# A change to a kernel

A Trainium2 kernel in raw Bass. Each change is traced through the code before it is run; then its result is given, and at the end why.

## The inputs

The reference program's inputs, by name, type and shape:

~~~text
x: float32 [4, 1024, 256]
ctx_1024: float32 [4, 64, 256]
L0_attn_W_qkv: float32 [256, 768]
L0_attn_b_qkv: float32 [768]
L0_attn_W_out: float32 [256, 256]
L0_attn_b_out: float32 [256]
L0_xattn_Wq: float32 [256, 256]
L0_xattn_bq: float32 [256]
L0_xattn_Wk: float32 [256, 256]
L0_xattn_bk: float32 [256]
L0_xattn_Wv: float32 [256, 256]
L0_xattn_bv: float32 [256]
L0_xattn_Wo: float32 [256, 256]
L0_xattn_bo: float32 [256]
L0_ffn_W_fc: float32 [1024, 256]
L0_ffn_ln_w: float32 [1024]
L0_ffn_ln_b: float32 [1024]
L0_ffn_W_proj: float32 [256, 1024]
~~~

## The kernel

This version passes the check below. Parts that the changes do not touch are left out, as marked.

~~~python
from contextlib import ExitStack
import concourse.bass as bass
from concourse import mybir
F32 = mybir.dt.float32
BF16 = mybir.dt.bfloat16
F32R = mybir.dt.float32r
ALU = mybir.AluOpType
ACT = mybir.ActivationFunctionType
AX = mybir.AxisListType
P = 128
B, S, E = 4, 1024, 256
H, D = 16, 16
CTX = 64
F = 1024
T = B * S
CH = 512
NCH = T // CH
BLK = CH // P
KT = E // P
HG = 4
NG = H // HG
GROUPS = B * NG
KB = S // P
QC = S // CH
MSLOTS = 66
UNITS = QC * KB
MAXT = UNITS * 4
SLOTS_Q = (0, 0, 1, 1, 0, 2)
SLOTS_K = (0, 1, 0, 1, 2, 0)
STACK = len(SLOTS_Q) * D
ROWS = STACK + 3
GROUP_LOADS = 16 * (2 * len(SLOTS_Q) + 1)
HT = F // P
PAIRS = H // 2
LN_EPS = 1e-5
ABS_EPS = 1e-6
X_T2, X_Q2, X_S, X_PT, X_PV, X_O2, X_OUT, X_T3 = 0, 2, (4, 12), (8, 16), 20, 22, (24, 25), 26
X_TILES = 28
X_BEFORE = [sum(i % 4 == r for i in X_OUT) for r in range(4)]
C_LOADS = 16 * (2 * KT + 7 + 9)
O_WRITES = 16 * (HG + 1)
PREP_STEPS = 2 + 2 * B + 2 + 4 + 2
SQ = QC * CH * H // P
def max_slot(t):
    return t + (t >= 8) + (t >= 40)
M_SLOTS = (41, 8)
def is_score(i):
    return any(s <= i < s + BLK for s in X_S)
def frees_before(i):
    return sum(1 for j in range(i % 4, i, 4) if not is_score(j))
X_USES = [frees_before(X_TILES + (r - X_TILES) % 4) for r in range(4)]
def free_count(c, i):
    return c * X_USES[i % 4] + frees_before(i) + X_BEFORE[i % 4]
def done_count(c, i):
    missing = sum(j <= i for j in X_OUT) if isinstance(c, int) and c == NCH - 1 else 0
    return X_TILES * c + i + 1 + len(X_OUT) - missing
def x1_count(c, k):
    r = X_OUT[k] % 4
    return c * X_USES[r] + X_BEFORE[r]
def build(nc, x, ctxT, wqkv, bqk, bv, wout, bout, wqT, bq2, wkT, bk2, wvT, bv2, woT, bo2,
          wfcT, lnw, lnb, wpT, ident_in, head_mask_in, half_mask_in, out):
    qk_scratch = nc.dram_tensor("qk_scratch", (3, 2 * E, T), BF16, kind="Internal").ap()
    v_scratch = nc.dram_tensor("v_scratch", (B, NG, P, KB, P), F32, kind="Internal").ap()
    m_scratch = nc.dram_tensor("m_scratch", (2 * GROUPS, 3, HG, CH), BF16, kind="Internal").ap()
    o_scratch = nc.dram_tensor("o_scratch", (NCH, E, CH), F32, kind="Internal").ap()
    s_scratch = nc.dram_tensor("s_scratch", (B, H, QC, CH), F32, kind="Internal").ap()
    r_scratch = nc.dram_tensor("r_scratch", (B, H, QC, CH), F32, kind="Internal").ap()
# ... lines 68 to 70 left out
    with ctx:
        def sb(name, shape, dt=F32, where=ctx):
            return where.enter_context(nc.sbuf_tensor(name, shape, dt))
        def sem(name):
            return ctx.enter_context(nc.semaphore(name))
        ps = ctx.enter_context(nc.psum_tensor("ps", [P, 8, 512], F32))
        ident = sb("ident", [P, P])
        ident_b = sb("ident_b", [P, P], BF16)
        head_mask = sb("head_mask", [P, 8])
# ... lines 80 to 88 left out
        b_o2 = sb("b_o2", [P, E])
        ln_w = sb("ln_w", [P, HT])
        ln_b = sb("ln_b", [P, HT])
        w_out = sb("w_out", [P, KT, E])
        w_q2 = sb("w_q2", [P, KT, E])
        w_o2 = sb("w_o2", [P, KT, E])
        t_fc = sb("t_fc", [P, KT, F])
        t_p = sb("t_p", [P, HT, E])
        b_f = sb("b_f", [P, E])
        s_c = sb("s_c", [P, B, SQ])
# ... lines 99 to 109 left out
        w_fc = sb("w_fc", [P, KT, F], F32, ab)
        w_p = sb("w_p", [P, HT, E], F32, ab)
        w_qkv = sb("w_qkv", [P, KT, 3 * E], F32, ab)
        w_k2 = sb("w_k2", [P, KT, E], F32, ab)
# ... lines 114 to 141 left out
        x1_b = sb("x1_b", [P, BLK, E])
        x2 = sb("x2", [P, BLK, E])
        x2_f = sb("x2_f", [P, 2, BLK, E])
        xn_1 = sb("xn_1", [P, BLK, E])
        xn_2 = sb("xn_2", [P, BLK, E])
        xn2T = sb("xn2T", [P, KT, CH])
        xn3T = sb("xn3T", [P, 2, KT, CH])
        q2T = sb("q2T", [P, KT, CH])
        kcur = sb("kcur", [P, KT * 8 * CTX])
        vcur = sb("vcur", [P, PAIRS, 2 * D])
        nmx = sb("nmx", [P, 2, 8])
        pe_ = sb("pe_", [P, BLK, CH])
        pT = sb("pT", [P, 2, 4, CH])
        psum = sb("psum", [P, 2, 8])
        rsum = sb("rsum", [P, 2, 8])
        o2T = sb("o2T", [P, KT, CH])
        gl = sb("gl", [P, 2, F])
        fstats = sb("fstats", [P, 2, 2, 6])
        fmv = sb("fmv", [P, 2, 2])
        fveps = sb("fveps", [P, 2])
        frstd = sb("frstd", [P, 2])
        xhat = sb("xhat", [P, BLK, F])
        fT = sb("fT", [P, 2, 2, CH])
        xo = sb("xo", [P, BLK, E])
        a_weights = sem("a_weights")
        c_weights = sem("c_weights")
        const_set = sem("const_set")
        ident_b_set = sem("ident_b_set")
        ones_set = sem("ones_set")
        abs_summed = sem("abs_summed")
        x_loaded = sem("x_loaded")
        stats_done = sem("stats_done")
        mv_ready = sem("mv_ready")
        veps_done = sem("veps_done")
        rstd_ready = sem("rstd_ready")
        xn_ready = sem("xn_ready")
        tr_done = sem("tr_done")
        xT_copied = sem("xT_copied")
        v_mm_done = sem("v_mm_done")
        v_copied = sem("v_copied")
# ... lines 182 to 226 left out
        frstd_ready = sem("frstd_ready")
        xhat_done = sem("xhat_done")
        hT_done = sem("hT_done")
        xh_high = sem("xh_high")
        fh_ready = sem("fh_ready")
        ft_ready = sem("ft_ready")
        acc_done = sem("acc_done")
        out_added = sem("out_added")
        out_written = sem("out_written")
        block = ctx.enter_context(nc.Block())
        @block.sync
        def _(sp):
            for n, (t, d) in enumerate(((ident, ident_in), (w_qkv, wqkv.rearrange("(k p) n -> p k n", p=P)),
                                        (b_qk, bqk), (b_v, bv.partition_broadcast(P)))):
                sp.dma_start(t[:], d).then_inc(a_weights, 16)
# ... lines 242 to 252 left out
            def load_group(b, g):
                for slots, base, dst in ((SLOTS_Q, 0, Qs[g]), (SLOTS_K, E, Ks[g])):
                    for i, part in enumerate(slots):
                        rows = qk_scratch[part, base + g * HG * D:base + (g + 1) * HG * D, bass.ts(b, S)]
                        sp.dma_start(dst[i * D:(i + 1) * D, :, :],
                                     rows.rearrange("(j d) t -> d j t", d=D)).then_inc(group_loaded[g], 16)
                sp.dma_start(Vs[g][:], v_scratch[b, g]).then_inc(group_loaded[g], 16)
# ... lines 260 to 270 left out
            def m_rows(f, g, qc):
                sp.wait_ge(m_copied, f + 1)
                sp.dma_start(m_scratch[f].rearrange("s j (k q) -> (s j k) q", q=P), mt[:]).then_inc(m_written, 16)
                sp.wait_ge(m_written, 16 * (f + 1))
                sp.dma_start(Qs[g][STACK:ROWS, :, qc * CH:(qc + 1) * CH], m_scratch[f]).then_inc(m_loaded, 16)
            def sums(scratch, b):
                return scratch[b].rearrange("h c (s q) -> (h c s) q", q=SQ)
            def r_write(b):
                sp.dma_start(sums(r_scratch, b), s_c[:, b, :]).then_inc(r_written, 16)
            def o_write(G, b, g, qc):
                sp.wait_ge(o_copied, 2 * G + qc + 1)
                for j in range(HG):
                    rows = slice((g * HG + j) * D, (g * HG + j + 1) * D)
                    sp.dma_start(o_scratch[b * QC + qc, rows, :], ot[32 * j:32 * j + D, :]).then_inc(o_written, 16)
                sp.dma_start(s_scratch[b, g * HG:(g + 1) * HG, qc, :], ot[D:P:2 * D, :]).then_inc(o_written, 16)
            m_rows(0, 0, 0)
            def phase_b(b, last):
                for g in range(NG):
                    G = b * NG + g
# ... lines 290 to 305 left out
            def load_o(b, qc):
                sp.dma_start(on_raw[:], o_scratch[b * QC + qc].rearrange("(k p) t -> p k t", p=P)).then_inc(on_loaded, 16)
                for k in range(KT):
                    sp.dma_start(r_raw[:, k, :], r_scratch[b, k * 8:(k + 1) * 8, qc, None, :].broadcast_to([8, D, CH])
                                 ).then_inc(on_loaded, 16)
            def load_xc(c):
                sp.dma_start(x_in[:], x_v[c]).then_inc(xc_loaded, 16)
# ... lines 313 to 321 left out
            def write_out(c):
                sp.wait_ge(out_added, 2 * c + 2)
                sp.dma_start(out_v[c], xo[:]).then_inc(out_written, 16)
            def phase_c(c, b, qc, first=False, last=False):
                if not last:
                    sp.wait_ge(o_normed, c + 1)
                    load_o(b, qc)
                    sp.wait_ge(xb_ready, c + 1)
                    load_xc(c + 1)
                if not first:
                    write_out(c - 2)
# ... lines 333 to 346 left out
        def _(pool):
# ... lines 348 to 353 left out
            def make_rstd(n, par=0):
                pool.wait_ge(mv_ready, n + 1)
                pool.tensor_tensor(veps[:, par], mv[:, par, :, 1], eps[:], ALU.add).then_inc(veps_done, 1)
                pool.wait_ge(veps_done, n + 1)
                pool.tensor_tensor(rstd[:, par], veps[:, par], mhalf[:], ALU.pow).then_inc(rstd_ready, 1)
            def part3(c, m):
                pool.wait_ge(part2_done, 4 * c + m + 1)
                pool.tensor_tensor(parts[:, m, 2, :], rest[:, m % 2, :], parts[:, m, 1, :],
                                   ALU.subtract).then_inc(parts_ready, 1)
# ... lines 363 to 384 left out
            def f_rstd(c, blk):
                n = BLK * c + blk
                s = blk % 2
                pool.wait_ge(fmv_ready, n + 1)
                pool.tensor_tensor(fveps[:, s:s + 1], fmv[:, s, 1:2], eps[:, 0:1], ALU.add).then_inc(fveps_done, 1)
                pool.wait_ge(fveps_done, n + 1)
                pool.tensor_tensor(frstd[:, s:s + 1], fveps[:, s:s + 1], mhalf[:, 0:1], ALU.pow).then_inc(frstd_ready, 1)
            def x_plus_b(c):
                pool.wait_ge(xc_loaded, 16 * (c + 1))
                pool.tensor_tensor(x_b[:], x_in[:], b_out[:, None, :].broadcast_to([P, BLK, E]),
                                   ALU.add).then_inc(xb_ready, 1)
            def normalise(c):
                pool.wait_ge(on_loaded, 16 * (1 + KT) * (c + 1))
                pool.tensor_tensor(onT[:], on_raw[:], r_raw[:], ALU.mult).then_inc(o_normed, 1)
            def probabilities(c, m, blk):
                n = 8 * c + 4 * m + blk
                pool.wait_ge(rsum_done, n + 1)
                p = pe_[:, blk, :].rearrange("p (h t) -> p h t", h=8)
                pool.tensor_tensor(p, p, rsum[:, blk % 2, :, None].broadcast_to([P, 8, CTX]), ALU.mult).then_inc(p_ready, 1)
            def x1_plus_b(c):
                for k in range(2):
                    pool.wait_ge(x_free[X_OUT[k] % 4], x1_count(c, k))
                pool.tensor_tensor(x1_b[:], x1[:], b_o2[:, None, :].broadcast_to([P, BLK, E]),
                                   ALU.add).then_inc(x1b_ready, 1)
            def x2_plus_b(c, c_min):
                if c_min >= 2:
                    pool.wait_ge(out_added, 2 * (c - 1))
                for i in (X_O2, X_O2 + 1):
                    pool.wait_ge(x_free[i % 4], free_count(c, i) + 1)
                pool.tensor_tensor(x2_f[:, c_min % 2], x2[:], b_f[:, None, :].broadcast_to([P, BLK, E]),
                                   ALU.add).then_inc(x2_kept, 1)
            pool.wait_ge(c_weights, C_LOADS)
            pool.wait_ge(prep_done, PREP_STEPS)
            normalise(0)
            x_plus_b(0)
            make_rstd(NCH)
            def phase_c(c, c_min=2, last=False):
                def ffn(blk):
                    if c_min >= 1:
                        f_rstd(c - 1, blk)
                x1_plus_b(c)
                if not last:
                    x_plus_b(c + 1)
                    normalise(c + 1)
                for m in range(KT):
                    for blk in range(BLK):
                        probabilities(c, m, blk)
                ffn(0)
                ffn(1)
                make_rstd(NCH + 2 * c + 1, 1)
                ffn(2)
                ffn(3)
                if not last:
                    make_rstd(NCH + 2 * c + 2)
                x2_plus_b(c, c_min)
            phase_c(0, 0)
            phase_c(1, 1)
            with pool.Fori(1, B - 1) as b:
                phase_c(2 * b, 2)
                phase_c(2 * b + 1, 3)
            phase_c(NCH - 2, 2)
            phase_c(NCH - 1, 3, last=True)
            for blk in range(BLK):
                f_rstd(NCH - 1, blk)
        @block.scalar
        def _(act):
            for h in range(2):
                for k in range(KT):
# ... lines 453 to 460 left out
            act.wait_ge(a_weights, 16 * 4)
            act.activation(ident_b[:], ident[:], ACT.Copy).then_inc(ident_b_set, 1)
            def xT_copy(c, par):
                for k in range(KT):
                    act.wait_ge(tr_done, 2 * c + k + 1)
                    act.activation(xnT_a[:, par, k, :], ps[:, k, :], ACT.Copy).then_inc(xT_copied, 1)
            def part1(c, m):
                act.wait_ge(qk_mm_done, 4 * c + m + 1)
                if m == 0:
                    act.wait_ge(parts_written, 16 * 4 * c)
                act.activation(parts[:, m, 0, :], ps[:, 4 + m, :], ACT.Identity,
                               bias=b_qk[:, m:m + 1]).then_inc(part1_done, 1)
            def part2(c, m):
                act.wait_ge(rest_done, 4 * c + m + 1)
                act.activation(parts[:, m, 1, :], rest[:, m % 2, :], ACT.Copy).then_inc(part2_done, 1)
# ... lines 476 to 499 left out
            def m_copy(f, qc):
                act.wait_ge(m_transposed, f + 1)
                act.wait_ge(m_written, 16 * f)
                act.activation(mt[:], ps[:, 5 + M_SLOTS[qc] % 3, :].bitcast(BF16)[0:48, 0:P], ACT.Copy).then_inc(m_copied, 1)
            def exps(U, par):
                for h in range(2):
                    act.wait_ge(st_done, 2 * U + h + 1)
                    act.activation(prob[:, par, h].rearrange("p a q -> p (a q)"),
                                   ps[:, 2 * h:2 * h + 2, :].rearrange("p a q -> p (a q)"),
                                   ACT.Exp).then_inc(exp_done, 1)
# ... lines 510 to 512 left out
            def phase_b(b, last):
                for g in range(NG):
                    G = b * NG + g
                    end = last and g == NG - 1
                    for s in range(UNITS):
                        U = G * UNITS + s
# ... lines 519 to 522 left out
                        if not (end and s == UNITS - 1):
                            act.wait_ge(pv_done, U)
                            exps(U + 1, (s + 1) % 2)
                        if s % KB == KB - 1:
                            qc = s // KB
                            act.wait_ge(pv_done, U + 1)
                            act.wait_ge(o_written, O_WRITES * (2 * G + qc))
                            act.activation(ot[:], ps[:, 4, :], ACT.Copy).then_inc(o_copied, 1)
            phase_b(0, False)
            with act.Fori(1, B - 1) as b:
                phase_b(b, False)
            phase_b(B - 1, True)
            def x_ready(c, i):
                act.wait_ge(x_done, done_count(c, i))
            def x_copy(c, i, dst, done=None):
                x_ready(c, i)
                act.activation(dst, ps[:, i % 4, :], ACT.Copy).then_inc(done or x_free[i % 4], 1)
            def gelu(c, blk):
                act.wait_ge(fc_done, BLK * c + blk + 1)
                act.wait_ge(xhat_done, BLK * c + max(blk - 1, 0))
                r = 4 + 2 * (blk % 2)
                act.activation(gl[:, blk % 2, :], ps[:, r:r + 2, :].rearrange("p a q -> p (a q)"),
                               ACT.Gelu).then_inc(gelu_done, 1)
            def ft_high(c, t):
                act.wait_ge(hT_done, HT * c + t + 1)
                act.activation(fT[:, t % 2, 0, :].bitcast(F32R), ps[:, 4 + t % 2, :], ACT.Identity,
                               scale=ln_w[:, t:t + 1]).then_inc(fh_ready, 1)
            def c_exp(c, m, blk):
                act.wait_ge(nmx_done, 8 * c + 4 * m + blk + 1)
                i = X_S[m] + blk
                for h in range(8):
                    a = act.activation(pe_[:, blk, h * CTX:(h + 1) * CTX], ps[:, i % 4, h * CTX:(h + 1) * CTX], ACT.Exp,
                                       bias=nmx[:, blk % 2, h:h + 1])
                a.then_inc(exp2_done, 1)
            def keys_and_values(b):
                act.activation(kcur[:], kbd[:, b], ACT.Copy).then_inc(kv_copied, 1)
                act.activation(vcur[:], vbd[:, b], ACT.Copy).then_inc(kv_copied, 1)
            def phase_c(c, b, c_min=2, last=False):
                def second(f, *a):
                    if c_min >= 2:
                        f(c - 2, *a)
                def first(f, *a):
                    if c_min >= 1:
                        f(c - 1, *a)
                def pT_copy(m, blk):
                    i = X_PT[m] + blk
                    x_ready(c, i)
                    act.activation(pT[:, m, :, blk * P:(blk + 1) * P],
                                   ps[:, i % 4, :].rearrange("p (r q) -> p r q", r=4),
                                   ACT.Copy).then_inc(x_free[i % 4], 1)
                for t in range(3):
                    second(ft_high, t)
                for k in range(KT):
                    x_copy(c, X_T2 + k, xn2T[:, k, :])
                second(ft_high, 3)
                for m in range(KT):
                    x_ready(c, X_Q2 + m)
                    act.activation(q2T[:, m, :], ps[:, (X_Q2 + m) % 4, :], ACT.Identity,
                                   scale=float(D) ** -0.5, bias=b_q2[:, m:m + 1]).then_inc(x_free[(X_Q2 + m) % 4], 1)
                c_exp(c, 0, 0)
                second(ft_high, 4)
                c_exp(c, 0, 1)
                second(ft_high, 5)
                c_exp(c, 0, 2)
                pT_copy(0, 0)
                c_exp(c, 0, 3)
                pT_copy(0, 1)
                second(ft_high, 6)
                pT_copy(0, 2)
                pT_copy(0, 3)
                c_exp(c, 1, 0)
                c_exp(c, 1, 1)
                second(ft_high, 7)
                c_exp(c, 1, 2)
                c_exp(c, 1, 3)
                pT_copy(1, 0)
                pT_copy(1, 1)
                first(gelu, 0)
                first(gelu, 1)
                pT_copy(1, 2)
                pT_copy(1, 3)
                for k in range(KT):
                    x_copy(c, X_PV + k, o2T[:, k, :])
                first(gelu, 2)
                if not last:
                    keys_and_values(b)
                first(gelu, 3)
                for k in range(KT):
                    x_copy(c, X_T3 + k, xn3T[:, 0, k, :].bitcast(F32R), xh_high)
            act.wait_ge(prep_done, PREP_STEPS)
            keys_and_values(0)
            phase_c(0, 0, 0)
            phase_c(1, 1, 1)
            with act.Fori(1, B - 1) as b:
                phase_c(2 * b, b)
                phase_c(2 * b + 1, b + 1)
            phase_c(NCH - 2, B - 1)
            phase_c(NCH - 1, None, last=True)
            for t in range(HT):
                ft_high(NCH - 2, t)
            for blk in range(BLK):
                gelu(NCH - 1, blk)
            for t in range(HT):
                ft_high(NCH - 1, t)
        @block.vector
        def _(dve):
            dve.memset(vx[:, :, :, D:32], float(E) ** 0.5).then_inc(ones_set, 1)
            def ln_stats(n, src, par=0):
                for blk in range(BLK):
                    i = dve.bn_stats(stats[:, par, blk, :], src[:, blk, :])
                i.then_inc(stats_done, 1)
                dve.wait_ge(stats_done, n + 1)
                dve.tensor_copy(touch[:], stats[:, par, 0, 0:1])
                for blk in range(BLK):
                    i = dve.bn_aggr(mv[:, par, blk, :], stats[:, par, blk, :])
                i.then_inc(mv_ready, 1)
            def ln_apply(n, src, dst, par=0):
                dve.wait_ge(rstd_ready, n + 1)
                for blk in range(BLK):
                    i = dve.tensor_scalar(dst[:, blk, :], src[:, blk, :], mv[:, par, blk, 0:1], rstd[:, par, blk:blk + 1],
                                          ALU.subtract, ALU.mult)
                i.then_inc(xn_ready, 1)
            def a_stats(c):
                dve.wait_ge(x_loaded, 16 * (c + 1))
                ln_stats(c, xa)
            def a_apply(c):
                dve.wait_ge(tr_done, 2 * c)
                ln_apply(c, xa, xn_a)
            def v_copy(c):
                dve.wait_ge(v_written, 16 * NG * c)
                for i in range(2):
                    dve.wait_ge(v_mm_done, 2 * c + i + 1)
                    dve.tensor_tensor(vx[:, 2 * i:2 * i + 2, :, 0:D],
                                      ps[:, 2 + i, :].rearrange("p (b h d) -> p b h d", b=2, h=H),
                                      b_v[:].rearrange("p (b h d) -> p b h d", b=1, h=H).broadcast_to([P, 2, H, D]),
                                      ALU.add).then_inc(v_copied, 1)
            def rest1(c, m):
                dve.wait_ge(parts_ready, 4 * c + max(m - 1, 0))
                dve.wait_ge(part1_done, 4 * c + m + 1)
                dve.scalar_tensor_tensor(out=rest[:, m % 2, :], in0=ps[:, 4 + m, :], scalar=b_qk[:, m:m + 1],
                                         in1=parts[:, m, 0, :], op0=ALU.add, op1=ALU.subtract).then_inc(rest_done, 1)
            def phase_a(c, last):
                if not last:
                    a_stats(c + 1)
                v_copy(c)
                if not last:
                    a_apply(c + 1)
                for m in range(4):
                    rest1(c, m)
# ... lines 672 to 679 left out
            def reduce_tile(G, t):
                dve.wait_ge(max_mm_done, MAXT * G + t + 1)
                qc, i = divmod(t, MAXT // 2)
                dve.tensor_reduce(maxes[:, qc, i // 2, i % 2:i % 2 + 1], ps[:, 5 + max_slot(t) % 3, :], AX.X,
                                  ALU.max).then_inc(max_reduced, 1)
# ... lines 685 to 702 left out
            def max_pass(G, splits=True):
                for t in range(MAXT):
                    reduce_tile(G, t)
                    if t % (MAXT // 2) < 5:
                        if t >= MAXT // 2:
                            split_max(2 * G, 0, t - MAXT // 2)
                        elif splits:
                            split_max(2 * G - 1, 1, t)
            max_pass(0, False)
            def phase_b(b, last):
                for g in range(NG - 1 if last else NG):
                    max_pass(b * NG + g + 1)
# ... lines 715 to 720 left out
            def reciprocals(n, lo, hi):
                dve.wait_ge(s_loaded, 16 * hi)
                dve.reciprocal(s_c[:, lo:hi, :], s_c[:, lo:hi, :]).then_inc(recip_done, 1)
# ... lines 724 to 727 left out
            for m in range(KT):
                src = ps[:, 5, m * B * CTX:(m + 1) * B * CTX].rearrange("p (b t) -> p b t", b=B)
                for h in range(8):
                    i = dve.tensor_scalar(kbd[:, :, (m * 8 + h) * CTX:(m * 8 + h + 1) * CTX], src, b_k2[:, m:m + 1], head_mask[:, h:h + 1],
                                          ALU.add, ALU.mult)
            i.then_inc(prep_done, 1)
# ... lines 734 to 757 left out
            for i, (w, ternary) in enumerate(((w_fc, t_fc), (w_p, t_p))):
# ... lines 759 to 766 left out
                dve.wait_ge(prep_done, n)
            dve.tensor_tensor(vx[:, 0:2].rearrange("p b h d -> p (b h d)").rearrange("p (t c) -> p t c", t=HT),
                              ln_b[:, :, None].broadcast_to([P, HT, P]),
                              ones[:, None, :].broadcast_to([P, HT, P]), ALU.mult).then_inc(prep_done, 1)
            n += 1
            dve.wait_ge(prep_mm, 5)
# ... lines 773 to 775 left out
            def x_ready(c, i):
                dve.wait_ge(x_done, done_count(c, i))
            def add_tile(c, i, dst, src, k):
                x_ready(c, i)
                dve.tensor_tensor(dst[:, 2 * k:2 * k + 2, :], ps[:, i % 4, :].rearrange("p (b e) -> p b e", b=2),
                                  src[:, 2 * k:2 * k + 2, :], ALU.add).then_inc(x_free[i % 4], 1)
            def x_sums(c, m, blk):
                n = 8 * c + 4 * m + blk
                dve.wait_ge(exp2_done, n + 1)
                dve.tensor_reduce(psum[:, blk % 2, :], pe_[:, blk, :].rearrange("p (h t) -> p h t", h=8), AX.X,
                                  ALU.add).then_inc(psum_done, 1)
            def x_recip(c, m, blk, first):
                n = 8 * c + 4 * m + blk
                if not first or 4 * m + blk >= 2:
                    dve.wait_ge(p_ready, n - 1)
                dve.wait_ge(psum_done, n + 1)
                dve.reciprocal(rsum[:, blk % 2, :], psum[:, blk % 2, :]).then_inc(rsum_done, 1)
            def scores(c, m, blk, first):
# ... lines 794 to 796 left out
                k = blk % 2
                if not first or 4 * m + blk >= 2:
                    dve.wait_ge(exp2_done, 8 * c + 4 * m + blk - 1)
                dve.tensor_reduce(nmx[:, k, :], s, AX.X, ALU.max, negate=True).then_inc(nmx_done, 1)
                if blk:
                    x_sums(c, m, blk - 1)
                    x_recip(c, m, blk - 1, first)
            def f_stats(c, blk):
                n = BLK * c + blk
                k = blk % 2
                dve.wait_ge(gelu_done, n + 1)
                for h in range(2):
                    i = dve.bn_stats(fstats[:, k, h, :], gl[:, k, h * 512:(h + 1) * 512])
                i.then_inc(fstats_done, 1)
                dve.wait_ge(fstats_done, n + 1)
                dve.tensor_copy(touch[:], fstats[:, k, 0, 0:1])
                dve.bn_aggr(fmv[:, k, :], fstats[:, k, :, :]).then_inc(fmv_ready, 1)
            def f_apply(c, blk):
                k = blk % 2
                dve.wait_ge(frstd_ready, BLK * c + blk + 1)
                dve.tensor_scalar(xhat[:, blk, :], gl[:, k, :], fmv[:, k, 0:1], frstd[:, k:k + 1],
                                  ALU.subtract, ALU.mult).then_inc(xhat_done, 1)
            def x1_half(c, k):
                r = X_OUT[k] % 4
                dve.wait_ge(x_done, (k + 1) if isinstance(c, int) and c == 0 else done_count(c - 1, X_OUT[k]))
                dve.tensor_tensor(x1[:, 2 * k:2 * k + 2, :], ps[:, r, :].rearrange("p (b e) -> p b e", b=2),
                                  x_b[:, 2 * k:2 * k + 2, :], ALU.add).then_inc(x_free[r], 1)
            def x1_stats(c):
                for k in range(2):
                    dve.wait_ge(x_free[X_OUT[k] % 4], x1_count(c, k))
                ln_stats(NCH + 2 * c, x1)
            def ft_low(c, t):
                dve.wait_ge(fh_ready, HT * c + t + 1)
                dve.scalar_tensor_tensor(out=fT[:, t % 2, 1, :].bitcast(F32R), in0=ps[:, 4 + t % 2, :],
                                         scalar=ln_w[:, t:t + 1], in1=fT[:, t % 2, 0, :],
                                         op0=ALU.mult, op1=ALU.subtract).then_inc(ft_ready, 1)
            def x3_low(c):
                for k in range(KT):
                    i = X_T3 + k
                    dve.wait_ge(xh_high, KT * c + k + 1)
                    dve.tensor_tensor(xn3T[:, 1, k, :].bitcast(F32R), ps[:, i % 4, :], xn3T[:, 0, k, :],
                                      ALU.subtract).then_inc(x_free[i % 4], 1)
            def f_out(c, par):
                dve.wait_ge(acc_done, c + 1)
                dve.wait_ge(x2_kept, c + 1)
                dve.wait_ge(out_written, 16 * c)
                for i in range(2):
                    dve.tensor_tensor(xo[:, 2 * i:2 * i + 2, :], ps[:, 6 + i, :].rearrange("p (b e) -> p b e", b=2),
                                      x2_f[:, par, 2 * i:2 * i + 2, :], ALU.add).then_inc(out_added, 1)
            dve.wait_ge(xb_ready, 1)
            for k in range(2):
                x1_half(0, k)
            x1_stats(0)
            def phase_c(c, c_min=2, last=False):
                def second(f, *a):
                    if c_min >= 2:
                        f(c - 2, *a)
                def first(f, *a):
                    if c_min >= 1:
                        f(c - 1, *a)
                fresh = c_min == 0
                ln_apply(NCH + 2 * c, x1, xn_1)
                for t in range(2, 4):
                    second(ft_low, t)
                scores(c, 0, 0, fresh)
                scores(c, 0, 1, fresh)
                second(ft_low, 4)
                scores(c, 0, 2, fresh)
                second(ft_low, 5)
                scores(c, 0, 3, fresh)
                if fresh:
                    reciprocals(1, B - 1, B)
                x_sums(c, 0, 3)
                x_recip(c, 0, 3, fresh)
                second(ft_low, 6)
                scores(c, 1, 0, fresh)
                scores(c, 1, 1, fresh)
                second(ft_low, 7)
                scores(c, 1, 2, fresh)
                second(f_out, c_min % 2)
                scores(c, 1, 3, fresh)
                x_sums(c, 1, 3)
                x_recip(c, 1, 3, fresh)
                first(f_stats, 0)
                first(f_apply, 0)
                first(f_stats, 1)
                first(f_apply, 1)
                dve.wait_ge(x1b_ready, c + 1)
                if not fresh:
                    dve.wait_ge(x2_kept, c)
                for k in range(2):
                    add_tile(c, X_O2 + k, x2, x1_b, k)
                for i in (X_O2, X_O2 + 1):
                    dve.wait_ge(x_free[i % 4], free_count(c, i) + 1)
                ln_stats(NCH + 2 * c + 1, x2, 1)
                first(f_stats, 2)
                ln_apply(NCH + 2 * c + 1, x2, xn_2, 1)
                first(f_apply, 2)
                first(f_stats, 3)
                if not last:
                    dve.wait_ge(xb_ready, c + 2)
                    x1_half(c + 1, 0)
                first(f_apply, 3)
                if not last:
                    x1_half(c + 1, 1)
                    x1_stats(c + 1)
                first(ft_low, 0)
                x3_low(c)
                first(ft_low, 1)
            phase_c(0, 0)
            phase_c(1, 1)
            with dve.Fori(1, B - 1) as b:
                phase_c(2 * b, 2)
                phase_c(2 * b + 1, 3)
            phase_c(NCH - 2, 2)
            phase_c(NCH - 1, 3, last=True)
            for t in range(2, HT):
                ft_low(NCH - 2, t)
            f_out(NCH - 2, 0)
            for blk in range(BLK):
                f_stats(NCH - 1, blk)
                f_apply(NCH - 1, blk)
            for t in range(HT):
                ft_low(NCH - 1, t)
            f_out(NCH - 1, 1)
        @block.tensor
        def _(pe):
            def mm(o, lhsT, rhs, k, n, **kw):
                return pe.matmul(o, lhsT, rhs, start=(k == 0), stop=(k == n - 1), **kw)
            def a_transpose(c):
                pe.wait_ge(xn_ready, c + 1)
                pe.wait_ge(xT_copied, 2 * c)
                for k in range(KT):
                    for blk in range(BLK):
                        i = pe.transpose(ps[:, k, blk * P:(blk + 1) * P], xn_a[:, blk, k * P:(k + 1) * P], ident[:])
                    i.then_inc(tr_done, 1)
            def a_v(c, par):
                pe.wait_ge(xT_copied, 2 * c + 2)
                pe.wait_ge(v_copied, 2 * c)
                for blk in range(BLK):
                    for k in range(KT):
                        i = mm(ps[:, 2 + blk // 2, (blk % 2) * E:(blk % 2 + 1) * E],
                               xnT_a[:, par, k, blk * P:(blk + 1) * P], w_qkv[:, k, 2 * E:3 * E], k, KT)
                    if blk % 2:
                        i.then_inc(v_mm_done, 1)
            def a_qk(c, m, par, first):
                if not first:
                    pe.wait_ge(rest_done, 4 * c + m - 3)
                for k in range(KT):
                    i = mm(ps[:, 4 + m, :], w_qkv[:, k, m * P:(m + 1) * P], xnT_a[:, par, k, :], k, KT)
                i.then_inc(qk_mm_done, 1)
            def phase_a(c, par, last=False):
                first = isinstance(c, int) and c == 0
                a_v(c, par)
                a_qk(c, 0, par, first)
                if not last:
                    a_transpose(c + 1)
                for m in range(1, 4):
                    a_qk(c, m, par, first)
# ... lines 956 to 964 left out
            def prepare(n):
                if n == 0:
# ... lines 967 to 969 left out
                    for m in range(KT):
                        for k in range(KT):
                            i = mm(ps[:, 5, m * B * CTX:(m + 1) * B * CTX].rearrange("p (b t) -> p b t", b=B),
                                   w_k2[:, k, m * P:(m + 1) * P], ctx_dup[:, k, :, 0, :], k, KT)
                elif n <= 2:
                    for b in (2 * n - 2, 2 * n - 1):
                        for k in range(KT):
                            i = mm(ps[:, 5 + n, (b % 2) * E:(b % 2 + 1) * E],
                                   ctx_dup[:, k, b, :, :].rearrange("p c t -> p (c t)"), w_v2[:, k, :], k, KT)
                elif n == 4:
                    pe.wait_ge(prep_done, PREP_STEPS - 1)
                    lb = vx[:, 0:2].rearrange("p b h d -> p (b h d)")
                    for t in range(HT):
                        i = mm(ps[:, 6, 0:E], lb[:, t * P:(t + 1) * P], t_p[:, t, :], t, HT)
                else:
                    pe.wait_ge(abs_summed, 2)
# ... lines 986 to 1000 left out
            def max_tile(G, g, t, first=False):
                qc, i = divmod(t, MAXT // 2)
                j, blk, half = i // 8, (i % 8) // 2, i % 2
                q0 = qc * CH + blk * P
                slot_free(G, max_slot(t), first)
                pe.matmul(ps[:, 5 + max_slot(t) % 3, :], Qs[g][0:STACK, j, q0:q0 + P],
                          Ks[g][0:STACK, j, half * 512:(half + 1) * 512], start=True, stop=True).then_inc(max_mm_done, 1)
# ... lines 1008 to 1042 left out
            def phase_b(b, last):
                for g in range(NG):
                    G = b * NG + g
                    end = last and g == NG - 1
                    g1 = (g + 1) % NG
                    for s in range(UNITS):
                        U = G * UNITS + s
# ... lines 1050 to 1080 left out
            def x_bank(c, i):
                before = i - 4
                if is_score(before):
                    m = 0 if before < X_S[1] else 1
                    pe.wait_ge(exp2_done, 8 * c + 4 * m + before - X_S[m] + 1)
                else:
                    pe.wait_ge(x_free[i % 4], free_count(c, i))
                return i % 4
            def pair_of_blocks(r, t, lhs, w):
                for h in range(2):
                    blk = 2 * t + h
                    for k in range(KT):
                        n = mm(ps[:, r, h * E:(h + 1) * E], lhs[:, k, blk * P:(blk + 1) * P], w[:, k, :], k, KT)
                n.then_inc(x_done, 1)
            def transposes(c, i, xn):
                for k in range(KT):
                    r = x_bank(c, i + k)
                    for blk in range(BLK):
                        n = pe.transpose(ps[:, r, blk * P:(blk + 1) * P], xn[:, blk, k * P:(k + 1) * P], ident[:])
                    n.then_inc(x_done, 1)
            def ready(c, i):
                pe.wait_ge(x_free[i % 4], free_count(c, i) + 1)
            def q2(c):
                for k in range(KT):
                    ready(c, X_T2 + k)
                for m in range(KT):
                    r = x_bank(c, X_Q2 + m)
                    for k in range(KT):
                        n = mm(ps[:, r, :], w_q2[:, k, m * P:(m + 1) * P], xn2T[:, k, :], k, KT)
                    n.then_inc(x_done, 1)
            def x_scores(c, m, blocks):
# ... lines 1112 to 1120 left out
                              start=True, stop=True).then_inc(x_done, 1)
            def x_pT(c, m, blocks):
                for blk in blocks:
                    r = x_bank(c, X_PT[m] + blk)
                    pe.wait_ge(p_ready, 8 * c + 4 * m + blk + 1)
                    for pr in range(4):
                        n = pe.transpose(ps[:, r, pr * P:(pr + 1) * P], pe_[:, blk, pr * P:(pr + 1) * P], ident[:])
                    n.then_inc(x_done, 1)
            def x_values(c):
                for m in range(KT):
                    for blk in range(BLK):
                        ready(c, X_PT[m] + blk)
                    r = x_bank(c, X_PV + m)
                    for pr in range(4):
                        n = pe.matmul(ps[32 * pr:32 * pr + 32, r, :], vcur[:, 4 * m + pr, :], pT[:, m, pr, :],
                                      start=True, stop=True)
                    n.then_inc(x_done, 1)
            def fc(c, blk):
                if blk == 0:
                    for i in (X_T3, X_T3 + 1):
                        ready(c, i)
                    pe.wait_ge(ft_ready, HT * c)
                elif blk == 1:
                    pe.wait_ge(out_added, 2 * c)
                else:
                    pe.wait_ge(gelu_done, BLK * c + blk - 1)
                for h in range(2):
                    for n, (part, k) in enumerate((part, k) for part in range(2) for k in range(KT)):
                        i = mm(ps[:, 4 + 2 * (blk % 2) + h, :], xn3T[:, part, k, blk * P:(blk + 1) * P].bitcast(F32R),
                               t_fc[:, k, h * 512:(h + 1) * 512].bitcast(F32R), n, 2 * KT)
                i.then_inc(fc_done, 1)
            def f_tile(c, t):
                if t < HT:
                    if t == 0:
                        pe.wait_ge(xhat_done, BLK * (c + 1))
                    elif t >= 2:
                        pe.wait_ge(ft_ready, HT * c + t - 1)
                    for blk in range(BLK):
                        i = pe.transpose(ps[:, 4 + t % 2, blk * P:(blk + 1) * P], xhat[:, blk, t * P:(t + 1) * P], ident[:])
                    i.then_inc(hT_done, 1)
                if t >= 1:
                    pe.wait_ge(ft_ready, HT * c + t)
                    for blk in range(BLK):
                        for part in range(2):
                            i = pe.matmul(ps[:, 6 + blk // 2, (blk % 2) * E:(blk % 2 + 1) * E],
                                          fT[:, (t - 1) % 2, part, blk * P:(blk + 1) * P].bitcast(F32R),
                                          t_p[:, t - 1, :].bitcast(F32R),
                                          start=(t == 1 and blk % 2 == 0 and part == 0), stop=(t == HT and part == 1),
                                          skip_group_check=True)
                    if t == HT:
                        i.then_inc(acc_done, 1)
            def phase_c(c, c_min=2, last=False):
                def second(f, *a):
                    if c_min >= 2:
                        f(c - 2, *a)
                def first(f, *a):
                    if c_min >= 1:
                        f(c - 1, *a)
                for t in range(3):
                    second(f_tile, t)
                pe.wait_ge(xn_ready, NCH + 2 * c + 1)
                transposes(c, X_T2, xn_1)
                second(f_tile, 3)
                q2(c)
                x_scores(c, 0, (0, 1))
                second(f_tile, 4)
                x_scores(c, 0, (2, 3))
                second(f_tile, 5)
                x_pT(c, 0, (0, 1))
                second(f_tile, 6)
                x_pT(c, 0, (2, 3))
                x_scores(c, 1, (0, 1))
                second(f_tile, 7)
                x_scores(c, 1, (2, 3))
                second(f_tile, 8)
                first(fc, 0)
                x_pT(c, 1, (0, 1))
                first(fc, 1)
                x_pT(c, 1, (2, 3))
                x_values(c)
                first(fc, 2)
                for k in range(KT):
                    ready(c, X_PV + k)
                for t in range(2):
                    pair_of_blocks(x_bank(c, X_O2 + t), t, o2T, w_o2)
                first(fc, 3)
                if not last:
                    pe.wait_ge(o_normed, c + 2)
                    for t in range(2):
                        pair_of_blocks(x_bank(c, X_OUT[t]), t, onT, w_out)
                pe.wait_ge(xn_ready, NCH + 2 * c + 2)
                transposes(c, X_T3, xn_2)
            pe.wait_ge(o_normed, 1)
            for t in range(2):
                pair_of_blocks(X_OUT[t] % 4, t, onT, w_out)
            phase_c(0, 0)
            phase_c(1, 1)
            with pe.Fori(2, NCH - 1) as c:
                phase_c(c)
            phase_c(NCH - 1, last=True)
            for t in range(HT + 1):
                f_tile(NCH - 2, t)
            for blk in range(BLK):
                fc(NCH - 1, blk)
            for t in range(HT + 1):
                f_tile(NCH - 1, t)
def kernel(x, ctx_1024, L0_attn_W_qkv, L0_attn_b_qkv, L0_attn_W_out, L0_attn_b_out,
           L0_xattn_Wq, L0_xattn_bq, L0_xattn_Wk, L0_xattn_bk, L0_xattn_Wv, L0_xattn_bv, L0_xattn_Wo, L0_xattn_bo,
           L0_ffn_W_fc, L0_ffn_ln_w, L0_ffn_ln_b, L0_ffn_W_proj):
    import numpy as np
    import concourse.bacc as bacc
    from concourse.bass_utils import run_bass_kernel_spmd
    def columns(v):
        return np.asarray(v).reshape(-1, P).T
    rows = np.arange(P)[:, None]
    arrays = {
        "x": np.asarray(x).reshape(T, E),
        "ctxT": np.asarray(ctx_1024).reshape(B * CTX, E).T,
        "wqkv": L0_attn_W_qkv, "bqk": columns(np.asarray(L0_attn_b_qkv)[:2 * E]), "bv": np.asarray(L0_attn_b_qkv)[2 * E:],
        "wout": L0_attn_W_out, "bout": L0_attn_b_out,
        "wqT": np.asarray(L0_xattn_Wq).T, "bq2": columns(L0_xattn_bq),
        "wkT": np.asarray(L0_xattn_Wk).T, "bk2": columns(L0_xattn_bk),
        "wvT": np.asarray(L0_xattn_Wv).T, "bv2": L0_xattn_bv,
        "woT": np.asarray(L0_xattn_Wo).T, "bo2": L0_xattn_bo,
        "wfcT": np.asarray(L0_ffn_W_fc).T, "lnw": columns(L0_ffn_ln_w), "lnb": columns(L0_ffn_ln_b),
        "wpT": np.asarray(L0_ffn_W_proj).T,
        "ident": np.eye(P, dtype=np.float32),
        "head_mask": (rows // D == np.arange(8)[None]).astype(np.float32),
        "half_mask": (rows // CTX == np.arange(2)[None]).astype(np.float32),
    }
    arrays = {f"in_{n}": np.ascontiguousarray(a) for n, a in arrays.items()}
    nc = bacc.Bacc("TRN2", target_bir_lowering=False, num_devices=1)
    args = [nc.dram_tensor(n, a.shape, mybir.dt.from_np(a.dtype), kind="ExternalInput").ap() for n, a in arrays.items()]
    out = nc.dram_tensor("out", (T, E), F32, kind="ExternalOutput").ap()
    build(nc, *args, out)
    r = run_bass_kernel_spmd(nc, [arrays], core_ids=[0])
    return r.results[0]["out"].reshape(B, S, E)
~~~

## The check

Each version is built for the chip and then run in the instruction-level simulator with its race detector on. The run must end, and the outputs must be finite and agree with the reference within bounds. A version can fail by a data race, a semaphore race, a deadlock, NaN or inf, wrong values, a read of memory that it has not written, or a refusal by the build. The simulator fills memory that was never written with NaN and refuses most reads of bytes that still belong to an earlier tile.

## Change 1, to the kernel above

~~~diff
--- before.py
+++ after.py
@@ -40,6 +40,7 @@
 C_LOADS = 16 * (2 * KT + 7 + 9)
 O_WRITES = 16 * (HG + 1)
 PREP_STEPS = 2 + 2 * B + 2 + 4 + 2
+TAIL = ((1, 2), (3,), (4, 5), (6, 7))
 SQ = QC * CH * H // P
 def max_slot(t):
     return t + (t >= 8) + (t >= 40)
@@ -429,10 +430,9 @@
                 for m in range(KT):
                     for blk in range(BLK):
                         probabilities(c, m, blk)
-                ffn(0)
-                ffn(1)
+                for blk in range(3):
+                    ffn(blk)
                 make_rstd(NCH + 2 * c + 1, 1)
-                ffn(2)
                 ffn(3)
                 if not last:
                     make_rstd(NCH + 2 * c + 2)
@@ -537,10 +537,10 @@
             def x_copy(c, i, dst, done=None):
                 x_ready(c, i)
                 act.activation(dst, ps[:, i % 4, :], ACT.Copy).then_inc(done or x_free[i % 4], 1)
-            def gelu(c, blk):
+            def gelu(c, blk, base=4):
                 act.wait_ge(fc_done, BLK * c + blk + 1)
                 act.wait_ge(xhat_done, BLK * c + max(blk - 1, 0))
-                r = 4 + 2 * (blk % 2)
+                r = base + 2 * (blk % 2)
                 act.activation(gl[:, blk % 2, :], ps[:, r:r + 2, :].rearrange("p a q -> p (a q)"),
                                ACT.Gelu).then_inc(gelu_done, 1)
             def ft_high(c, t):
@@ -570,7 +570,7 @@
                     act.activation(pT[:, m, :, blk * P:(blk + 1) * P],
                                    ps[:, i % 4, :].rearrange("p (r q) -> p r q", r=4),
                                    ACT.Copy).then_inc(x_free[i % 4], 1)
-                for t in range(3):
+                for t in range(1, 3):
                     second(ft_high, t)
                 for k in range(KT):
                     x_copy(c, X_T2 + k, xn2T[:, k, :])
@@ -604,9 +604,10 @@
                 for k in range(KT):
                     x_copy(c, X_PV + k, o2T[:, k, :])
                 first(gelu, 2)
+                first(gelu, 3)
                 if not last:
                     keys_and_values(b)
-                first(gelu, 3)
+                first(ft_high, 0)
                 for k in range(KT):
                     x_copy(c, X_T3 + k, xn3T[:, 0, k, :].bitcast(F32R), xh_high)
             act.wait_ge(prep_done, PREP_STEPS)
@@ -618,10 +619,10 @@
                 phase_c(2 * b + 1, b + 1)
             phase_c(NCH - 2, B - 1)
             phase_c(NCH - 1, None, last=True)
-            for t in range(HT):
-                ft_high(NCH - 2, t)
             for blk in range(BLK):
-                gelu(NCH - 1, blk)
+                for t in TAIL[blk]:
+                    ft_high(NCH - 2, t)
+                gelu(NCH - 1, blk, 0)
             for t in range(HT):
                 ft_high(NCH - 1, t)
         @block.vector
@@ -881,6 +882,8 @@
                 first(f_apply, 0)
                 first(f_stats, 1)
                 first(f_apply, 1)
+                first(f_stats, 2)
+                first(f_apply, 2)
                 dve.wait_ge(x1b_ready, c + 1)
                 if not fresh:
                     dve.wait_ge(x2_kept, c)
@@ -889,9 +892,6 @@
                 for i in (X_O2, X_O2 + 1):
                     dve.wait_ge(x_free[i % 4], free_count(c, i) + 1)
                 ln_stats(NCH + 2 * c + 1, x2, 1)
-                first(f_stats, 2)
-                ln_apply(NCH + 2 * c + 1, x2, xn_2, 1)
-                first(f_apply, 2)
                 first(f_stats, 3)
                 if not last:
                     dve.wait_ge(xb_ready, c + 2)
@@ -900,6 +900,7 @@
                 if not last:
                     x1_half(c + 1, 1)
                     x1_stats(c + 1)
+                ln_apply(NCH + 2 * c + 1, x2, xn_2, 1)
                 first(ft_low, 0)
                 x3_low(c)
                 first(ft_low, 1)
@@ -910,12 +911,13 @@
                 phase_c(2 * b + 1, 3)
             phase_c(NCH - 2, 2)
             phase_c(NCH - 1, 3, last=True)
-            for t in range(2, HT):
-                ft_low(NCH - 2, t)
-            f_out(NCH - 2, 0)
             for blk in range(BLK):
+                for t in TAIL[blk]:
+                    if t > 1:
+                        ft_low(NCH - 2, t)
                 f_stats(NCH - 1, blk)
                 f_apply(NCH - 1, blk)
+            f_out(NCH - 2, 0)
             for t in range(HT):
                 ft_low(NCH - 1, t)
             f_out(NCH - 1, 1)
@@ -1135,18 +1137,20 @@
                         n = pe.matmul(ps[32 * pr:32 * pr + 32, r, :], vcur[:, 4 * m + pr, :], pT[:, m, pr, :],
                                       start=True, stop=True)
                     n.then_inc(x_done, 1)
-            def fc(c, blk):
+            def fc(c, blk, base=4):
                 if blk == 0:
                     for i in (X_T3, X_T3 + 1):
                         ready(c, i)
-                    pe.wait_ge(ft_ready, HT * c)
+                    if base:
+                        pe.wait_ge(ft_ready, HT * c)
                 elif blk == 1:
-                    pe.wait_ge(out_added, 2 * c)
+                    if base:
+                        pe.wait_ge(out_added, 2 * c)
                 else:
                     pe.wait_ge(gelu_done, BLK * c + blk - 1)
                 for h in range(2):
                     for n, (part, k) in enumerate((part, k) for part in range(2) for k in range(KT)):
-                        i = mm(ps[:, 4 + 2 * (blk % 2) + h, :], xn3T[:, part, k, blk * P:(blk + 1) * P].bitcast(F32R),
+                        i = mm(ps[:, base + 2 * (blk % 2) + h, :], xn3T[:, part, k, blk * P:(blk + 1) * P].bitcast(F32R),
                                t_fc[:, k, h * 512:(h + 1) * 512].bitcast(F32R), n, 2 * KT)
                 i.then_inc(fc_done, 1)
             def f_tile(c, t):
@@ -1176,7 +1180,7 @@
                 def first(f, *a):
                     if c_min >= 1:
                         f(c - 1, *a)
-                for t in range(3):
+                for t in range(1, 3):
                     second(f_tile, t)
                 pe.wait_ge(xn_ready, NCH + 2 * c + 1)
                 transposes(c, X_T2, xn_1)
@@ -1199,15 +1203,16 @@
                 x_pT(c, 1, (2, 3))
                 x_values(c)
                 first(fc, 2)
+                first(fc, 3)
                 for k in range(KT):
                     ready(c, X_PV + k)
                 for t in range(2):
                     pair_of_blocks(x_bank(c, X_O2 + t), t, o2T, w_o2)
-                first(fc, 3)
                 if not last:
                     pe.wait_ge(o_normed, c + 2)
                     for t in range(2):
                         pair_of_blocks(x_bank(c, X_OUT[t]), t, onT, w_out)
+                first(f_tile, 0)
                 pe.wait_ge(xn_ready, NCH + 2 * c + 2)
                 transposes(c, X_T3, xn_2)
             pe.wait_ge(o_normed, 1)
@@ -1218,10 +1223,11 @@
             with pe.Fori(2, NCH - 1) as c:
                 phase_c(c)
             phase_c(NCH - 1, last=True)
-            for t in range(HT + 1):
-                f_tile(NCH - 2, t)
             for blk in range(BLK):
-                fc(NCH - 1, blk)
+                for t in TAIL[blk]:
+                    f_tile(NCH - 2, t)
+                fc(NCH - 1, blk, 0)
+            f_tile(NCH - 2, HT)
             for t in range(HT + 1):
                 f_tile(NCH - 1, t)
 def kernel(x, ctx_1024, L0_attn_W_qkv, L0_attn_b_qkv, L0_attn_W_out, L0_attn_b_out,
~~~

### Trace

1. The diff, hunk by hunk.
   - `TAIL` is a new constant: tile numbers 1 to 7 split over four blocks.
   - Pool `phase_c`: `ffn(2)` moves before `make_rstd(NCH + 2 * c + 1, 1)`. It touches fveps, frstd, rstd.
   - ACT `gelu` gains `base` (PSUM banks 4-7, or 0-3 with base 0).
   - ACT `phase_c`: `second(ft_high, 0)` becomes `first(ft_high, 0)` before the X_T3 copies, and `gelu 3` moves before `keys_and_values`.
   - ACT tail: `ft_high(NCH - 2, t)` interleaves with `gelu(NCH - 1, blk, 0)`.
   - DVE `phase_c`: `f_stats`/`f_apply` 2 move before the O2 additions, and `ln_apply` to xn_2 moves after `x1_stats(c + 1)`.
   - DVE tail: `ft_low` interleaves with `f_stats`/`f_apply` of the last chunk, and `f_out(NCH - 2, 0)` follows them.
   - PE `fc` gains `base`; base 0 drops the ft_ready and out_added waits.
   - PE `phase_c`: `f_tile(c-1, 0)` moves to the end of phase c, and `fc 3` moves before the O2 tiles.
   - PE tail: `f_tile(NCH-2, t)` interleaves with `fc(NCH-1, blk, 0)`, then `f_tile(NCH - 2, HT)`.

2. Pool and DVE order in the body. Can they wait on each other? DVE runs f 0, 1, 2, O2 additions, `ln_stats(2c+1)`, `f_stats 3`, `x1_half`, `f_apply 3`, `x1_stats`, `ln_apply`. Pool runs rstd for f 0, 1, 2, `make_rstd(2c+1)`, `ffn(3)`, `make_rstd(2c+2)`. Each Pool item follows its DVE producer in the same order. `f_stats 2` needs gelu 2, which needs fc 2; PE issues fc 2 after `x_values` and before O2, and nothing there needs `add_tile`. The order closes.
   Slots of fmv and frstd: block 2 reuses slot 0, and DVE has read it in `f_apply 0` before it signals fmv for block 2.

3. `ln_apply(NCH + 2 * c + 1, ...)` now comes after `x1_stats(c + 1)`. Is mv overwritten? `x1_stats` uses par 0 and this `ln_apply` uses par 1. rstd has the same two parities. rstd_ready may already stand one higher, which `wait_ge` allows, and xn_ready still counts in order. x1 may be overwritten because `dve.wait_ge(x1b_ready, c + 1)` precedes it.

4. `fc 3` earlier on PE. It waits `gelu_done >= BLK*(c-1) + 2`, so gelu 1 has left banks 6 and 7. ACT's gelu 3 waits `xhat_done >= BLK*(c-1) + 2`, so gl slot 1 has been read by `f_apply 1`. `keys_and_values` still follows the PV copies, whose x_done comes after `x_values` in PE order; the Trainium skill's tensor-engine page states that matmuls complete in program order. This closes.

5. `f_tile(c-1, 0)` at the end of phase c. It waits `xhat_done >= BLK*c`, hence `f_apply(c-1, 3)`. That needs `x1_half(c+1, 0)`, whose X_OUT tiles PE issued just before. Bank 4 last held fc 2, which gelu 2 has read. fT slot 0 was last read by `f_tile(c-2, 7)`, earlier on PE, and `ft_high(c-1, 0)` waits on hT_done behind it. The counts agree: phase 1 does tile 0 of chunk 0, phase 2 does tiles 1 to 8, and phase NCH-1 = 7 does tile 0 of chunk 6. ACT and DVE meet it with ft_high 0 and ft_low 0 in the same phase. No cycle appears.

6. In the body, does xhat survive? Tiles 1 to 7 of chunk c-2 are transposed in phase c before `first(fc, 0)`. The write `f_apply(c-1, 0)` follows fc 0, gelu 0 and `f_stats 0`, hence all those reads. The body closes.

7. Tail banks. `fc(7, 0, 0)` writes banks 0 and 1; the last tiles there are 20 and 21, since X_OUT is skipped in the last chunk. PE waited for their copies with `ready(c, X_PV + k)`. Block 1 uses banks 2 and 3, freed by `ready(c, i)` for 26 and 27 at block 0. Blocks 2 and 3 wait on gelu_done. Banks 6 and 7 now hold chunk 6's accumulation throughout, and base 0 avoids them. The dropped waits guard banks 4 to 7 only. `f_tile(7, 1)` restarts bank 6 after `ft_low(7, 0)`, which DVE issues after `f_out(6)`. The banks close.

8. Tail, xhat. The buffer is `xhat = sb("xhat", [P, BLK, F])`, with one copy for all chunks. `f_tile` reads `xhat[:, blk, t * P:(t + 1) * P]` for all four blk. `f_apply` writes `xhat[:, blk, :]`, the whole of F. Does every chunk-6 read now precede the chunk-7 write?
   PE order: f_tile(6,1), f_tile(6,2), fc(7,0), f_tile(6,3), fc(7,1), f_tile(6,4), f_tile(6,5), fc(7,2), f_tile(6,6), f_tile(6,7), fc(7,3), f_tile(6,8).
   DVE order: ft_low(6,2), f_stats(7,0), f_apply(7,0), ft_low(6,3), f_stats(7,1), f_apply(7,1), and so on.

9. What `f_apply(7, 0)` waits for: `dve.wait_ge(frstd_ready, BLK * c + blk + 1)`, that is 29, from Pool after fmv_ready 29, after gelu_done 29, after fc_done 29. That reaches back to fc(7,0) on PE. Its DVE predecessor ft_low(6,2) reaches back to hT_done 6*8+3 = 51, the transposes of tile 2. Neither reaches tile 3, which PE issues after fc(7,0).
   In the other direction, the transposes of f_tile(6,3) wait `ft_ready >= 48 + 2 = 50`, which is ft_low(6,1), issued by DVE before f_apply(7,0). No wait on xhat_done stands there; that wait is only for `t == 0`.
   So the read of xhat[:, 0, 384:512] by tile 3 and the write of xhat[:, 0, :] are ordered by nothing.

10. Could the rest of the tail hide it? f_tile(6,4) waits `ft_ready >= 52` before its matmuls, which is ft_low(6,3), issued by DVE after f_apply(7,0). Tile 5's transposes follow those matmuls, so they read block 0 of chunk 7 on every schedule: chunk 6's output would be wrong as well. Block 1 has the same trouble: f_apply(7,1) needs gelu(7,1), behind fc(7,1), and the transposes of tile 4 follow fc(7,1) with a wait for ft_ready 51, which is ft_low(6,2).

11. Does the tail hang first? ACT runs ft_high 1, 2, gelu 0, ft_high 3, gelu 1, and so on. Each ft_high needs its PE transposes, issued in the same order. ft_low 2 needs only ft_high 2; tile 3's matmuls wait for 51, which is ft_low 2, and DVE passes it before f_stats 0. Nothing circular appears, so the tail runs to the conflicting accesses.

12. Finding: the body holds, but the tail places chunk 7's xhat writes among chunk 6's xhat reads in one buffer. The first conflicting pair, PE's tile 3 transposes against `f_apply(7, 0)`, has no order in either direction, and the race detector should meet it before outputs are compared. Wrong values for chunk 6 lie behind it. The forecast is a data race.

Verdict before the run: it fails with a data race (chance of passing: 3 in 100).

### Result

The version failed with a data race.

~~~text
RaceCondition: Single-core race (core 0)
WRITE(xhat) without proper synchronization with prior op READ(xhat) which is PE instruction #4826, but this WRITE is only synchronized with PE instructions through #4825.
Prior Instruction I-14497 :  PE Matmult wait:S[ft_ready]>=50 out=[dt.float32@ps_set+2560:[[4096, 128], [1, 128]]] in=[dt.float32@ident_set:[[128, 128], [1, 128]], dt.float32@xhat_set+384:[[4096, 128], [1, 128]]] start_tensor_calc=True stop_tensor_calc=True is_transpose=True tile_size=(128, 128) tile_position=(0, 0) 
Current Instruction I-8299 : DVE TensorScalarPtr wait:S[frstd_ready]>=29 out=[dt.float32@xhat_set:[[4096, 128], [1, 1024]]] in=[dt.float32@gl_set:[[2048, 128], [1, 1024]], dt.float32@fmv_set:[[4, 128], [1, 1]], dt.float32@frstd_set:[[2, 128], [1, 1]]] op0=AluOpType.subtract reverse0=False op1=AluOpType.mult reverse1=False apply_transpose=False is_tensor_scalar_addr=False is_scalar_tensor_tensor=False is_tensor_tensor_scan=False negate_second_output=False  update:S[xhat_done]++1
~~~

## Trying a fix

Step 9 found this: I-14497 is tile 3's transpose of chunk 6, waiting for ft_ready 50. I-8299 is f_apply(7, 0), waiting for frstd_ready 29 and covering PE only through #4825, not #4826. Chunk 7 needs its own xhat storage; pT is idle by then.

~~~diff
--- before.py
+++ after.py
@@ -165,4 +165,7 @@
         fT = sb("fT", [P, 2, 2, CH])
         xo = sb("xo", [P, BLK, E])
+        xhat_end = pT[:].rearrange("p m r q -> p (m r q)").rearrange("p (b f) -> p b f", b=BLK)
+        def xhat_of(c):
+            return xhat_end if isinstance(c, int) and c == NCH - 1 else xhat
         a_weights = sem("a_weights")
         c_weights = sem("c_weights")
@@ -816,5 +819,5 @@
                 k = blk % 2
                 dve.wait_ge(frstd_ready, BLK * c + blk + 1)
-                dve.tensor_scalar(xhat[:, blk, :], gl[:, k, :], fmv[:, k, 0:1], frstd[:, k:k + 1],
+                dve.tensor_scalar(xhat_of(c)[:, blk, :], gl[:, k, :], fmv[:, k, 0:1], frstd[:, k:k + 1],
                                   ALU.subtract, ALU.mult).then_inc(xhat_done, 1)
             def x1_half(c, k):
@@ -1161,5 +1164,5 @@
                         pe.wait_ge(ft_ready, HT * c + t - 1)
                     for blk in range(BLK):
-                        i = pe.transpose(ps[:, 4 + t % 2, blk * P:(blk + 1) * P], xhat[:, blk, t * P:(t + 1) * P], ident[:])
+                        i = pe.transpose(ps[:, 4 + t % 2, blk * P:(blk + 1) * P], xhat_of(c)[:, blk, t * P:(t + 1) * P], ident[:])
                     i.then_inc(hT_done, 1)
                 if t >= 1:
~~~

Chunk 6 keeps xhat, while chunk 7 writes the 4096 floats per partition of pT. Their last readers, x_values(7), precede fc(7, 0) on PE, and f_stats waits for the gelu behind it, so reuse is ordered. No space or semaphore count changes. The tail's waits still close: tile 5 needs ft_low(6, 4), behind gelu 1 and fc 1, both issued earlier. The remaining risks are the merged view of pT and a fault in left-out lines. Chance of passing: 90 in 100.

The patched version passed the check.

The run confirms that the patched version passes the whole check, including the outputs of chunks 6 and 7; it was not run on a chip. The patch cures the fault by giving chunk 7 its own storage, adds no wait and keeps every interleaving of the change. It gives up only the independence of `pT`, which the tail now needs after `x_values(7)`. Separate storage is not the only cure, as "Chunk 7 needs its own xhat storage" suggests: the former tail order, with every `f_tile(NCH - 2, t)` ahead of the first `fc(NCH - 1, blk)`, also orders the accesses, but it takes back the tail's interleaving.

## Why change 1 failed

The rule is read before overwrite: in a buffer with one copy that another engine reads, the write's waits have to reach back past that engine's last read of the old values in the bytes it overwrites. It comes from the message and the code. Before the change, PE issued every `f_tile(NCH - 2, t)` ahead of the first `fc(NCH - 1, blk)`, so the write's chain through fc_done covered every read.

A chip would be harmed: tile 5's transposes follow matmuls that wait for DVE work issued after `f_apply(7, 0)`, so chunk 6 would read chunk 7's block 0 (not run).

The trace in hindsight. Steps 8 and 9 decided the case, and they hold: the message names the pair that step 9 gives. The run settles the doubt in step 11, since the tail reached these accesses without a hang. Step 10's further faults, block 1 against tile 4 and tile 5 reading chunk 7's data, were not shown by a run; the patched version has neither, because chunk 7 writes `xhat_end`. Its pass in the simulator also supports steps 2 to 7 on the body order and the banks.

To carry over. When a kernel's tail is changed to interleave one chunk's remaining reads with the next chunk's work, check each single-copy buffer: follow the overwrite's waits back and see whether they reach the last read of the old values in those bytes, in the reader's new issue order.
